# A change to a kernel

A Trainium2 kernel in Tile. Each change is traced through the code before it is run; then its result is given, and at the end why.

## The inputs

From the reference program:

~~~python
kernel_name = 'mk_gps_d1_gnn_r16_cd2c35'
~~~

The reference program's inputs, by name, type and shape:

~~~text
x: float32 [625, 1024]
src: int32 [20000]
dst: int32 [20000]
L0_gnn_W_self0: float32 [1024, 1024]
L0_gnn_W_neigh0: float32 [1024, 1024]
L0_gnn_b0: float32 [1024]
L0_gnn_W_self1: float32 [1024, 1024]
L0_gnn_W_neigh1: float32 [1024, 1024]
L0_gnn_b1: float32 [1024]
L0_mix_Wq: float32 [1024, 1024]
L0_mix_Wk: float32 [1024, 1024]
L0_mix_Wv: float32 [1024, 1024]
L0_mix_Wo: float32 [1024, 1024]
L0_mix_bo: float32 [1024]
L0_ffn_router_w: float32 [1024, 8]
L0_ffn_w1: float32 [8, 1024, 1024]
L0_ffn_w2: float32 [8, 1024, 1024]
L0_ffn_shared_gate_up: float32 [1024, 2048]
L0_ffn_shared_down: float32 [1024, 1024]
L0_ffn_shared_gate_w: float32 [1024, 1]
~~~

## The kernel

This version passes the check below. Parts that the changes do not touch are left out, as marked.

~~~python
from contextlib import ExitStack
import concourse.bass as bass
import concourse.tile as tile
from concourse import mybir
from concourse.bass import ds
from concourse._compat import with_exitstack
from concourse.masks import make_identity
F32 = mybir.dt.float32
F32R = mybir.dt.float32r
F16 = mybir.dt.float16
BF16 = mybir.dt.bfloat16
I32 = mybir.dt.int32
U32 = mybir.dt.uint32
AF = mybir.ActivationFunctionType
ALU = mybir.AluOpType
AX = mybir.AxisListType
N = 625
T = 125
NT = N // T
NP = N + 1
# ... lines 21 to 31 stand in the diff
OVB = 6
ROWS = REG + OVB * 128
# ... lines 34 to 40 stand in the diff
MAGIC = 1.5 * 2.0 ** 23
@with_exitstack
def gps_layer(ctx: ExitStack, tc: tile.TileContext, x, src, dst,
              ws0, wn0, b0, ws1, wn1, b1, wq, wk, wv, wo, bo,
              router_w, w1, w2, sgu, sdown, sgw, out):
    nc = tc.nc
    const = ctx.enter_context(tc.tile_pool(name="const", bufs=1))
    big = ctx.enter_context(tc.tile_pool(name="big", bufs=6))
    wts = ctx.enter_context(tc.tile_pool(name="wts", bufs=3))
    tmp = ctx.enter_context(tc.tile_pool(name="tmp", bufs=5))
    small = ctx.enter_context(tc.tile_pool(name="small", bufs=4))
    psum = ctx.enter_context(tc.tile_pool(name="psum", bufs=8, space=bass.MemoryType.PSUM))
    dram = ctx.enter_context(tc.tile_pool(name="dram", bufs=1, space=bass.MemoryType.DRAM))
    def slot_t(name, dt=F32R):
        t = big.tile([128, KT, NP], dt, name=name, tag="big")
        return t
    def slot_n(name, dt=F32):
        t = big.tile([128, NT, D], dt, name=name, tag="big")
        return t
    def bank(name="ps"):
        return psum.tile([128, 512], F32, name=name, tag="ps")
    def split(srcap, hi, lo, eng=None):
        return (nc.scalar.copy(hi, srcap), (eng or nc.vector).tensor_sub(lo, srcap, hi.bitcast(F32)))
    class Stream:
        def __init__(self, ahead, pair=None):
            self.pair, self.one, self.ready = pair, None, []
# ... lines 67 to 69 left out
        def add(self, ap):
            self.todo.append(ap)
        def load(self, upto):
            while self.loaded < min(upto, len(self.todo), self.stop or upto):
# ... lines 74 to 76 left out
                if self.one is not None:
                    r = self.one
                elif self.more is not None and self.loaded % 2:
                    r = self.more.tile([128, D], F32, name="wmore", tag="wmore", bufs=MORE)
                else:
                    r = wts.tile([128, D], F32, name="wraw", tag="wraw")
# ... lines 83 to 88 left out
        def next(self, eng=None):
            if self.ready:
                return self.ready.pop(0)
            i = self.used
            self.used += 1
            self.load(max(i + self.ahead, i + 1))
            ap = self.todo[i]
            r = self.raw.pop(i)
            if self.pair is not None:
                hi, lo = self.pair[:, i % 2, 0, :], self.pair[:, i % 2, 1, :]
            else:
                hi = wts.tile([128, D], F32R, name="whi", tag="whi")
                lo = wts.tile([128, D], F32R, name="wlo", tag="wlo")
            split(r, hi, lo, eng)
            b = ap.shape[2]
            return (hi.rearrange("p (a b) -> p a b", b=b), lo.rearrange("p (a b) -> p a b", b=b))
# ... lines 105 to 107 left out
    def rows_ap(w, half, u):
        return w.rearrange("(k p) n -> p k n", p=128)[:, 2 * u:2 * u + 2, half * 512:(half + 1) * 512]
    def row_aps(w):
        return [rows_ap(w, half, u) for half in range(2) for u in range(4)]
# ... lines 112 to 114 left out
    def add_ws(w, base=0):
        for o in range(KT):
            st.add(cols_ap(w, base + o))
    def add_ts(w):
        for ap in row_aps(w):
            st.add(ap)
# ... lines 121 to 128 left out
    for o in range(KT):
        st.add(cols_ap(sgu, o))
        st.add(cols_ap(sgu, KT + o))
    def turned_aps(w):
        return [rows_ap(w, half, u) for half, u in TURNED]
    turns, turn_v = None, {}
    def ranked(w, aps, r, i):
        if r not in turn_v:
            turn_v[r] = nc.sync.value_load(turns[0:1, r:r + 1], min_val=0, max_val=NE - 1)
        return aps(w[ds(turn_v[r], 1)].rearrange("e k n -> (e k) n"))[i]
    for r in RANKS:
        for w, aps in ((w1, pair_aps), (w2, row_aps)) if r < WIDE else ((w1, row_aps), (w2, turned_aps)):
            for i in range(8):
                st.add(lambda w=w, aps=aps, r=r, i=i: ranked(w, aps, r, i))
    st.stop = len(st.todo)
    add_ts(sdown)
    def ts_half(xh, xl, accs, first=True, last=True, step=None):
        for u in range(4):
            wh, wl = st.next()
            for t in range(NT):
                c = slice(t * T, (t + 1) * T)
                for k in range(2):
                    kt = 2 * u + k
                    f = first and kt == 0
                    s = last and kt == KT - 1
                    nc.tensor.matmul(accs[t][:T, :], xh[:, kt, c], wh[:, k, :], start=f, stop=False)
                    nc.tensor.matmul(accs[t][:T, :], xh[:, kt, c], wl[:, k, :], start=False, stop=False)
                    nc.tensor.matmul(accs[t][:T, :], xl[:, kt, c], wh[:, k, :], start=False, stop=s)
            if step:
                step(u)
    def ws_tile(xh, xl, accs, parts, last=True, w=None, step=None):
        wh, wl = w or st.next()
        for kt in range(KT):
            for (c0, n), ps in zip(parts, accs):
                c = slice(c0, c0 + n)
                s = last and kt == KT - 1
                nc.tensor.matmul(ps[:, :n], wh[:, kt, :], xh[:, kt, c], start=kt == 0, stop=False)
                nc.tensor.matmul(ps[:, :n], wh[:, kt, :], xl[:, kt, c], start=False, stop=False)
# ... lines 167 to 172 stand in the diff
    nc.vector.memset(warm, 1.0)
# ... lines 174 to 181 stand in the diff
    psw = bank("pswarm")
    for i in range(WARM):
        nc.tensor.matmul(psw, cold[:, :128], cold, start=i == 0, stop=i == WARM - 1)
    mid = edgep.tile([128, 1], F32, name="mid")
    nc.gpsimd.memset(mid, MAGIC)
    def stats(xt, mv, half=None, order=None):
        st6 = half if half is not None else small.tile([128, 2, 6], F32, name="bnst")
        for h in range(2):
            if half is None:
                order(nc.vector.bn_stats(st6[:T, h, :], xt[:, h * 512:(h + 1) * 512]))
        nc.vector.bn_aggr(mv, st6[:T])
    def inv_std(var, y, z, a):
        nc.vector.tensor_scalar(a, var, EPS, None, op0=ALU.add)
# ... lines 195 to 198 left out
        nc.vector.tensor_scalar(z, z, -0.5, 1.5, op0=ALU.mult, op1=ALU.add)
        nc.vector.tensor_mul(y, y, z)
    def normalise(eng, yt, xt, mean, y, z):
        if eng is nc.vector:
            nc.vector.tensor_scalar(yt, xt, mean, y, op0=ALU.subtract, op1=ALU.mult)
        else:
            nc.vector.scalar_tensor_tensor(z, mean, -1.0, y, op0=ALU.mult, op1=ALU.mult)
            nc.scalar.activation(yt, xt, AF.Identity, bias=z, scale=y)
    def by_k(nat):
        return nat.rearrange("p (c k) -> p k c", k=KT)
    def to_t(nat, t, hi, lo, order=None):
        for g in range(2):
            ps = bank("pst").rearrange("p (a b) -> p a b", b=128)
            for k in range(4):
                kt = 4 * g + k
                tr = nc.tensor.transpose(ps[:, k, :T], nat[:, kt], ident[:T, :T])
                if order:
                    order(tr)
            done = split(ps[:, :, :T], hi[:, 4 * g:4 * g + 4, t * T:(t + 1) * T],
                         lo[:, 4 * g:4 * g + 4, t * T:(t + 1) * T])
        return done
    def pad(*tiles):
        for t in tiles:
            nc.vector.memset(t[:, :, N:NP].bitcast(F32), 0.0)
    def recip(dsttile, a, scratch):
        nc.vector.reciprocal(dsttile, a)
        nc.vector.scalar_tensor_tensor(scratch, dsttile, -1.0, a, op0=ALU.mult, op1=ALU.mult)
        nc.vector.tensor_scalar(scratch, scratch, 2.0, None, op0=ALU.add)
# ... lines 227 to 233 stand in the diff
        keep(nc.sync.dma_start(xts[:T, t, :], x[t * T:(t + 1) * T, :]))
# ... lines 235 to 241 stand in the diff
    lnv = const.tile([128, NT, 2], F32, name="lnv")
    lnt = const.tile([128, 3, NT], F32, name="lnt")
    def first_stats(t):
        stats(xts[:T, t, :], lnv[:T, t, :], order=keep)
    def first_norm(a, b):
        inv_std(lnv[:T, a:b, 1], lnt[:T, 0, a:b], lnt[:T, 1, a:b], lnt[:T, 2, a:b])
        y, z = lnt[:T, 0, :], lnt[:T, 1, :]
        nc.vector.scalar_tensor_tensor(z[:, a:b], lnv[:T, a:b, 0], -1.0, y[:, a:b], op0=ALU.mult, op1=ALU.mult)
        for t in range(a, b):
            xt = xts[:T, t, :]
            if t % 2:
                nc.scalar.activation(xt, xt, AF.Identity, bias=z[:, t:t + 1], scale=y[:, t:t + 1])
            else:
# ... lines 255 to 271 stand in the diff
        first_norm(0, 2)
        first_stats(2)
# ... lines 274 to 281 stand in the diff
    def keys_back(o):
        ke = kbuf[:, o % 3, :N]
        for t0, n in ((0, 3), (3, 2)):
            ps = bank("pskt").rearrange("p (a b) -> p a b", b=128)
            for t in range(n):
                nc.tensor.transpose(ps[:T, t, :], ke[:, (t0 + t) * T:(t0 + t + 1) * T], ident)
            nc.scalar.copy(knat[:T, t0:t0 + n, o * 128:(o + 1) * 128], ps[:T, :n, :])
    def keys_exp(o):
        ke = kbuf[:, o % 3, :N]
        mx = small.tile([128, 2], F32, name="mx")
        nc.vector.reduce_max(mx[:, 0:1], ke, axis=AX.X)
        nc.vector.tensor_scalar(mx[:, 1:2], mx[:, 0:1], -1.0, None, op0=ALU.mult)
        nc.scalar.activation(ke, ke, AF.Exp, bias=mx[:, 1:2], accum_out=ksum[:, o:o + 1])
    wks, kps = {}, [None]
    def keys_step(s):
# ... lines 297 to 299 left out
        if s in (0, 2, 4):
            wks[o] = st.next(nc.gpsimd)
        if (o, i, h) == (1, 1, 0):
            wks[3] = st.next(nc.gpsimd)
        if i == 0 and h == 0 and 2 < o < 2 * KT - 1:
            wks[o + 1] = st.next(nc.gpsimd if o < KT else None)
        if h == 0:
            kps[0] = bank("psk")
        wh, wl = wks[o]
        c0, n = ((0, 2 * T), (2 * T, NP - 2 * T))[i] if o < 3 else PARTS[i]
        c, ps = slice(c0, c0 + n), kps[0]
        for kt in range(4 * h, 4 * h + 4):
            nc.tensor.matmul(ps[:, :n], wh[:, kt, :], xnh[:, kt, c], start=kt == 0, stop=False)
            nc.tensor.matmul(ps[:, :n], wh[:, kt, :], xnl[:, kt, c], start=False, stop=False)
            nc.tensor.matmul(ps[:, :n], wl[:, kt, :], xnh[:, kt, c], start=False, stop=kt == KT - 1)
        if h == 1:
            n = min(n, N - c0)
            if o < KT:
                nc.scalar.copy(kbuf[:, o % 3, c0:c0 + n], ps[:, :n])
            else:
                nc.scalar.activation(hself[:, o - KT, c0:c0 + n], ps[:, :n], AF.Identity,
                                     bias=b0t[:, o - KT:o - KT + 1])
    ks = [0]
    def keys_steps(n):
        for _ in range(n):
            k = ks[0]
            ks[0] += 1
            if 8 <= k < 4 * KT + 8 and k % 4 == 0:
                keys_exp((k - 8) // 4)
            if 12 <= k < 4 * KT + 12 and k % 4 == 0:
                keys_back((k - 12) // 4)
            if k < 8 * KT:
                keys_step(k)
    with tc.high_priority():
        keys_steps(4)
        first_stats(3)
        first_stats(4)
        first_norm(2, NT)
        first_turn(2, keep)
# ... lines 339 to 423 stand in the diff
    psb = bank("psb")
# ... lines 425 to 466 stand in the diff
            nc.tensor.transpose(ps[:, t, :T], degs[:T, 2, t0 + t:t0 + t + 1].to_broadcast([T, 128]), ident[:T, :T])
        nc.scalar.copy(dinv[:, t0 * T:(t0 + n) * T].rearrange("p (a b) -> p a b", b=T), ps[:, :n, :T])
    xsd = dram.tile([ROWS, D], F32, name="xsd")
    ysd = dram.tile([ROWS, D], F32, name="ysd")
    zt = const.tile([128, 256], F32, name="zt")
    zrows = [(xsd, r) for r in range(0, ROWS, 256)] + [(ysd, r) for r in range(REG, ROWS, 256)]
    def fill():
        for i, (buf, r) in enumerate(zrows):
            if i:
                nc.gpsimd.memset(zt, 0.0)
            else:
                nc.gpsimd.tensor_scalar(zt, hself[:, 7, :256], 0.0, 0.0, op0=ALU.max, op1=ALU.min)
            nc.gpsimd.dma_start(buf[r:r + 256, :].rearrange("(p a) (c d) -> p (a c) d", p=128, d=256),
                                zt[:, None, :].to_broadcast([128, 8, 256]))
    fill()
    qt = slot_t("qt", F32)
    def queries_back(half, t, q):
        qf = q.rearrange("p h d -> p (h d)")
        pt = bank("psqt").rearrange("p (a b) -> p a b", b=128)
        for k in range(4):
            nc.tensor.transpose(pt[:, k, :T], qf[:T, k * 128:(k + 1) * 128], ident[:T, :T])
        nc.scalar.copy(qt[:, 4 * half:4 * half + 4, t * T:(t + 1) * T], pt[:, :, :T])
    def queries(half, accs):
        for t in range(NT):
            ps = accs[t][:T, :].rearrange("p (h d) -> p h d", d=64)
            q = tmp.tile([128, 8, 64], F32, name="q", tag="tmp")
            qm = small.tile([128, 3, 8], F32, name="qm")
            nc.vector.reduce_max(qm[:T, 0, :], ps, axis=AX.X)
            nc.vector.tensor_tensor(q[:T], ps, qm[:T, 0, :, None].to_broadcast([T, 8, 64]), op=ALU.subtract)
            nc.scalar.activation(q[:T], q[:T], AF.Exp)
            nc.vector.reduce_sum(qm[:T, 0, :], q[:T], axis=AX.X)
            recip(qm[:T, 1, :], qm[:T, 0, :], qm[:T, 2, :])
# ... lines 499 to 522 stand in the diff
    for half in range(2):
        accs = [bank("psv") for _ in range(NT)]
        ts_half(xnh, xnl, accs, step=lambda u: values_step(half, u))
        vnat = vnat or slot_n("vnat")
        for t in range(NT):
            (nc.scalar.copy if t % 2 else nc.vector.tensor_copy)(
# ... lines 529 to 535 stand in the diff
        for t in range(NT):
            c = slice(o * 128, (o + 1) * 128)
            nc.tensor.matmul(ps[:, :128], knat[:T, t, c], vnat[:T, t, c], start=t == 0, stop=t == NT - 1)
# ... lines 539 to 544 stand in the diff
            n = min(n, N - c0)
            ps = bank("psa")
            nc.tensor.matmul(ps[:, :n], cbd[:, o, :], qt[:, o, c0:c0 + n], start=True, stop=True)
            split(ps[:, :n], aoh[:, o, c0:c0 + n], aol[:, o, c0:c0 + n])
    bsums = big.tile([128, 2, D], F32, name="bsums", tag="big")
    bsum = bsums[:, 0, :]
    nc.gpsimd.dma_start(bsum[:T], b1[None, :].to_broadcast([T, D]))
    nc.gpsimd.dma_start(bsums[:T, 1, :], bo[None, :].to_broadcast([T, D]))
    nc.gpsimd.tensor_add(bsum[:T], bsum[:T], bsums[:T, 1, :])
    accd = dram.tile([N, D], F32, name="accd")
    for half in range(2):
        hs = slice(half * 512, (half + 1) * 512)
        accs = [bank("pso") for _ in range(NT)]
        ts_half(aoh, aol, accs)
        for t in range(NT):
            xr = tmp.tile([128, 512], F32, name="xr", tag="tmp")
            nc.gpsimd.dma_start(xr[:T], x[t * T:(t + 1) * T, hs])
            nc.gpsimd.tensor_add(xr[:T], xr[:T], bsum[:T, hs])
            nc.vector.tensor_add(xr[:T], accs[t][:T, :], xr[:T])
            nc.gpsimd.dma_start(accd[t * T:(t + 1) * T, hs], xr[:T])
    def neighbours(xh, xl, gh, gl):
        for half in range(2):
            hs = slice(half * 512, (half + 1) * 512)
            accs = [bank("psg") for _ in range(NT)]
            ts_half(xh, xl, accs)
            for t in range(NT):
# ... lines 571 to 582 stand in the diff
        nc.vector.scalar_tensor_tensor(htl[:, o, :N], hr[:, :N], 0.0, hth[:, o, :N].bitcast(F32),
                                       op0=ALU.max, op1=ALU.subtract)
    hrs = None
    for group in ((0, 1, 2), (3, 4, 5), (6, 7)):
        accs = {o: [bank("psag") for _ in PARTS] for o in group}
        def part(o, s, g, a, start=False, stop=False):
            for (c0, n), ps in zip(PARTS, accs[o]):
                nc.tensor.matmul(ps[:, :n], g[:T, s, o * 128:(o + 1) * 128], a[:T, s, c0:c0 + n],
                                 start=start, stop=stop)
        for o in group:
            part(o, 0, g0h, ath, start=True)
# ... lines 594 to 604 stand in the diff
            for (c0, n), ps in zip(PARTS, accs[o]):
                c = slice(c0, min(c0 + n, N))
                nc.vector.tensor_mul(hr[:, c], ps[:, :min(n, N - c0)], dinv[:, c])
            nc.vector.tensor_add(hr[:, :N], hr[:, :N], hself[:, o, :N])
            nc.scalar.activation(hth[:, o, :N], hr[:, :N], AF.Relu)
# ... lines 610 to 613 left out
    g1h, g1l = slot_n("g1h", F32R), slot_n("g1l", F32R)
    neighbours(hth, htl, g1h, g1l)
    x2 = slot_n("x2")
    for half in range(2):
        hs = slice(half * 512, (half + 1) * 512)
        accs = [bank("psx") for _ in range(NT)]
        ts_half(hth, htl, accs)
# ... lines 621 to 626 stand in the diff
            to_t(by_k(xfn[:T, t, :]), t, xfh, xfl, tc.keep_in_program_order)
    def last_mean(group, before=(), after={}):
        accs = {t: [bank("psm") for _ in range(2)] for t in group}
        def mean(t, s, a, g, start=False, stop=False):
            for h in range(2):
                nc.tensor.matmul(accs[t][h][:T, :], a[:T, s, t * T:(t + 1) * T], g[:T, s, h * 512:(h + 1) * 512],
                                 start=start, stop=stop)
        for t in group:
            mean(t, 0, ath, g1h, start=True)
# ... lines 636 to 647 stand in the diff
                xh = x2[:T, t, h * 512:(h + 1) * 512]
                nc.vector.scalar_tensor_tensor(xh, accs[t][h][:T, :], degs[:T, 2, t:t + 1], xh,
                                               op0=ALU.mult, op1=ALU.add)
                nc.vector.bn_stats(xst[:T, t, h, :], xh)
            last_norm(t)
            turn(after.get(t, ()))
    xfh, xfl, xfn = slot_t("xfh"), slot_t("xfl"), slot_n("xfn")
    pad(xfh, xfl)
    def last_norm(t):
        stats(None, lnv[:T, t, :], xst[:, t])
        y, z, a = (lnt[:T, i, t:t + 1] for i in range(3))
        inv_std(lnv[:T, t, 1:2], y, z, a)
        normalise(nc.scalar if t < NT - 1 else nc.vector, by_k(xfn[:T, t, :]),
# ... lines 661 to 666 stand in the diff
    nc.gpsimd.memset(rwf, 0.0)
    nc.gpsimd.dma_start(rwf[:, :, 0:NE], router_w.rearrange("(k p) e -> p k e", p=128))
    nc.gpsimd.dma_start(rwf[:, :, NE:NE + 1], sgw.rearrange("(k p) e -> p k e", p=128))
    rwp = late.tile([128, KT, 2, 10], F32R, name="rwp")
    rwz = late.tile([128, KT, 2, 10], F32R, name="rwz")
    split(rwf, rwp[:, :, 0, :], rwp[:, :, 1, :])
    nc.gpsimd.memset(rwz.bitcast(F32), 0.0)
    nc.gpsimd.tensor_copy(rwz[:, :, 0, :], rwp[:, :, 0, :].bitcast(F32))
    lgt = late.tile([20, NP], F32, name="lgt")
    def logits():
        for c0, n in PARTS:
            ps = bank("psr")
            c = slice(c0, c0 + n)
# ... lines 680 to 683 left out
    SPARTS = ((0, 3 * T - 1), (3 * T - 1, NP - 3 * T + 1))
    def shared_mul(o, g, u):
        for i, (c0, n) in enumerate(SPARTS):
            n = min(n, N - c0)
            sx = tmp.tile([128, 3 * T], F32, name="sgt", tag="tmp")
            nc.scalar.activation(sx[:, :n], g[i][:, :n], AF.Silu)
            nc.vector.tensor_mul(sx[:, :n], sx[:, :n], u[i][:, :n])
            split(sx[:, :n], sth[:, o, c0:c0 + n], stl[:, o, c0:c0 + n])
    wg, wu = st.next(), st.next()
    ga, up = [bank("psga")], [bank("psup")]
    ws_tile(xfh, xfl, ga, SPARTS[:1], w=wg)
    turn((3,))
    ws_tile(xfh, xfl, up, SPARTS[:1], w=wu)
    to_t(by_k(xfn[:T, 4, :]), 4, xfh, xfl)
    ga.append(bank("psga"))
    up.append(bank("psup"))
# ... lines 700 to 705 left out
    nc.gpsimd.iota(it8, pattern=[[1, NE]], base=0, channel_multiplier=0,
                   allow_small_or_imprecise_dtypes=True)
    onesb = late.tile([128, 128], BF16, name="onesb")
    nc.vector.memset(onesb, 1.0)
    before = late.tile([128, 128], BF16, name="before")
    jp = late.tile([128, 128], F32, name="jp")
    nc.gpsimd.iota(jp, pattern=[[1, 128]], base=0, channel_multiplier=-1,
                   allow_small_or_imprecise_dtypes=True)
    nc.vector.tensor_scalar(before, jp, 0.0, None, op0=ALU.is_gt)
    def rt(name, *shape, dt=F32):
        return late.tile([128, *shape], dt, name=name)
    bc = lambda ap, n: ap[:, :, None].to_broadcast([T, NT, n])
    b8 = lambda ap: ap[:, None, :].to_broadcast([T, NT, NE])
# ... lines 719 to 723 left out
    def expert_load(row, blocks):
        xb = late.tile([128, 2, D], F32, name="xb")
        if blocks == 1:
            after_scatters(nc.gpsimd.dma_start(xb[:, 0, :], xsd[ds(row, 128), :]))
        else:
            for q in range(4):
                after_scatters(nc.gpsimd.dma_start(
                    xb[q * 32:(q + 1) * 32].rearrange("r b f -> r (b f)").rearrange("r (t f) -> r t f", f=256),
                    xsd[ds(row, 256), q * 256:(q + 1) * 256].rearrange("(t r) f -> r t f", r=32)))
        return xb
    def expert_in(xb, blocks):
        xs = big.tile([128, 2, KT, 128 * blocks], F32R, name="xs", tag="big")
        if blocks == 1:
            for g in range(2):
                ps = bank("psxt").rearrange("p (a b) -> p a b", b=128)
                for k in range(4):
                    nc.tensor.transpose(ps[:, k, :], by_k(xb[:, 0, :])[:, 4 * g + k], ident)
                split(ps, xs[:, 0, 4 * g:4 * g + 4, :], xs[:, 1, 4 * g:4 * g + 4, :])
        else:
            for b in range(2):
                rows = xb[:, b, :].rearrange("p (t c k) -> p t k c", k=KT, c=32)
                for g in range(2):
                    k = slice(4 * g, 4 * g + 4)
                    raw = tmp.tile([128, 4, 128], F32, name="raw", tag="tmp")
                    tc.keep_in_program_order(nc.vector.transpose(
                        raw.rearrange("p k (t r) -> p t k r", r=32), rows[:, :, k]))
                    split(raw, xs[:, 0, k, b * 128:(b + 1) * 128], xs[:, 1, k, b * 128:(b + 1) * 128], nc.gpsimd)
# ... lines 751 to 755 left out
    r8 = lambda ap, n=T: ap[:, None, :].to_broadcast([n, NE, NE])
    c8 = lambda ap, n=T: ap[:, :, None].to_broadcast([n, NE, NE])
    turns = rt("turns", NE, dt=I32)
    for o in range(1, KT):
        if o == 2:
            lg, lgl = rt("lg", NT, 10), rt("lgl", NT, 10)
            pst = bank("pslt").rearrange("p (t e) -> p t e", e=32)
            for t in range(NT):
                nc.tensor.transpose(pst[:T, t, :20], lgt[:20, t * T:(t + 1) * T], ident[:20, :20])
            nc.scalar.copy(lgl[:T], pst[:T, :NT, 10:20])
# ... lines 766 to 768 left out
            nc.vector.reduce_max(pm[:T], lg[:T, :, :NE], axis=AX.X)
            nc.vector.tensor_tensor(prob[:T], lg[:T, :, :NE], bc(pm[:T], NE), op=ALU.subtract)
            nc.scalar.activation(prob[:T], prob[:T], AF.Exp)
            nc.vector.reduce_sum(pm[:T], prob[:T], axis=AX.X)
            recip(pq[:T], pm[:T], pscr[:T])
            nc.vector.tensor_tensor(prob[:T], prob[:T], bc(pq[:T], NE), op=ALU.mult)
# ... lines 775 to 786 left out
            hot = rt("hot", NT, NE, dt=BF16)
            nc.vector.tensor_add(hot[:T], oh[0][:T], oh[1][:T])
        if o == 3:
# ... lines 790 to 805 left out
            base, cap = rt("base", NE), rt("cap", NE)
# ... lines 807 to 878 left out
        for half in range(2):
# ... lines 880 to 887 left out
        for b, acc in enumerate(accs):
# ... lines 889 to 897 left out
    def expert_narrow(row, xs, nxt, between=None):
        he = big.tile([128, 2, KT, 128], F32R, name="he", tag="big")
        s = [None, None]
        def turn(g):
# ... lines 902 to 905 left out
        for half in range(2):
            acc = bank("pse")
# ... lines 908 to 912 left out
            s[half] = tmp.tile([128, 512], F32, name="set", tag="tmp")
            nc.scalar.activation(s[half], acc, AF.Silu)
        r = between() if between else None
        accs = [bank("psy") for _ in range(2)]
        for i, (half, u) in enumerate(TURNED):
# ... lines 918 to 921 left out
        for half in range(2):
# ... lines 923 to 938 left out
    with tc.If(n_over > 0):
        with tc.For_i(0, n_over, 1) as j:
            ej = nc.values_load(oi[0:1, ds(j, 1)], min_val=0, max_val=NE - 1)
            row = REG + j * 128
# ... lines 943 to 956 left out
    for half in range(2):
        hs = slice(half * 512, (half + 1) * 512)
        accs = [bank("psz") for _ in range(NT)]
# ... lines 960 to 991 left out
~~~

## The check

Each version is built for the chip and then run in the instruction-level simulator with its race detector on. The run must end, and the outputs must be finite and agree with the reference within bounds. A version can fail by a data race, a semaphore race, a deadlock, NaN or inf, wrong values, a read of memory that it has not written, or a refusal by the build. The simulator fills memory that was never written with NaN and refuses most reads of bytes that still belong to an earlier tile. Tile gives a tile its slot at its first write; tiles of one tag take their slots in the order in which the code first writes them, while other ready work may be reordered; a deadlock over slots is found when the kernel is built.

## Change 1, to the kernel above

~~~diff
--- before.py
+++ after.py
@@ -21,11 +21,11 @@
 D = 1024
 KT = D // 128
 E = 20000
-SUB = 5
-NSUB = E // (T * SUB)
-GS = 6
-NG = -(-NSUB // GS)
+NG = 10
+CH = E // (T * NG)
+WIN = 128
 HW = 313
+RING = 22
 NE = 8
 WIDE = 6
 REG = 128 * (NE + WIDE)
@@ -34,7 +34,6 @@
 TURNED = [(half, 2 * g + u) for g in range(2) for half in range(2) for u in range(2)]
 RANKS = (0, 1, 2, 6, 3, 4, 5, 7)
 WARM = 20
-SW = 2
 MORE = 3
 PARTS = ((0, 314), (314, 312))
 EPS = 1e-5
@@ -167,6 +166,8 @@
                 nc.tensor.matmul(ps[:, :n], wl[:, kt, :], xh[:, kt, c], start=False, stop=s)
             if step:
                 step()
+    at_ctx = ExitStack()
+    atp = at_ctx.enter_context(tc.tile_pool(name="atp", bufs=1))
     edge_ctx = ExitStack()
     edgep = edge_ctx.enter_context(tc.tile_pool(name="edgep", bufs=1))
     warm = const.tile([1, 1], F32, name="warm")
@@ -174,8 +175,8 @@
     nc.scalar.activation(warm, warm, AF.Sqrt)
     ident = const.tile([128, 128], F32, name="ident")
     make_identity(nc, ident)
-    iota = edgep.tile([128, N], F16, name="iota")
-    nc.gpsimd.iota(iota, pattern=[[1, N]], base=0, channel_multiplier=0,
+    iota = edgep.tile([128, NP], F16, name="iota")
+    nc.gpsimd.iota(iota, pattern=[[1, NP]], base=0, channel_multiplier=0,
                    allow_small_or_imprecise_dtypes=True)
     cold = edgep.tile([128, 512], BF16, name="cold")
     nc.vector.memset(cold, 0.0)
@@ -227,7 +228,7 @@
         nc.vector.tensor_mul(dsttile, dsttile, scratch)
     xnh, xnl = slot_t("xnh"), slot_t("xnl")
     pad(xnh, xnl)
-    ei = big.tile([128, 2, SUB * T], I32, name="ei", tag="big")
+    ei = big.tile([128, 2, CH * T], I32, name="ei", tag="big")
     xts = big.tile([128, NT, D], F32, name="xts", tag="big")
     keep = tc.keep_in_program_order
     def load_x(t):
@@ -235,7 +236,7 @@
     for t in range(2):
         load_x(t)
     for i, e in enumerate((src, dst)):
-        keep(nc.sync.dma_start(ei[:NSUB, i, :], e.rearrange("(p c) -> p c", p=NSUB)))
+        keep(nc.sync.dma_start(ei[:NG, i, :], e.rearrange("(p c) -> p c", p=NG)))
     st.load(1)
     for t in range(2, NT):
         load_x(t)
@@ -255,17 +256,18 @@
                 nc.vector.tensor_scalar(xt, xt, lnv[:T, t, 0:1], y[:, t:t + 1], op0=ALU.subtract, op1=ALU.mult)
     def first_turn(t, order=None):
         return to_t(xts[:T, t, :].rearrange("p (k c) -> p k c", c=128), t, xnh, xnl, order)
-    edges = big.tile([128, 4, SUB * T], F32, name="edges", tag="big")
-    nc.scalar.copy(edges[:NSUB, 0:2, :], ei[:NSUB])
-    edt = edgep.tile([128, 2 * SUB, NSUB], F32, name="edt")
-    sval = edgep.tile([128, SUB, NSUB], F32, name="sval")
-    nval = edgep.tile([128, SUB, NSUB], F32, name="nval")
-    pse = bank("psed").rearrange("p (a b) -> p a b", b=NSUB)
-    for i in range(2 * SUB):
-        nc.tensor.transpose(pse[:T, i, :], edges[:NSUB, i // SUB, (i % SUB) * T:(i % SUB + 1) * T],
-                            ident[:NSUB, :NSUB])
-    nc.scalar.copy(edt[:T], pse[:T, :2 * SUB, :])
-    esrc, edst = edt[:T, :SUB, :], edt[:T, SUB:, :]
+    edges = big.tile([128, 2, CH * T], F32, name="edges", tag="big")
+    nc.scalar.copy(edges[:NG], ei[:NG])
+    edt = edgep.tile([128, 2 * CH, NG], F32, name="edt")
+    pse = bank("psed")[:, :2 * CH * NG].rearrange("p (a b) -> p a b", b=NG)
+    for i in range(2 * CH):
+        nc.tensor.transpose(pse[:T, i, :], edges[:NG, i // CH, (i % CH) * T:(i % CH + 1) * T], ident[:NG, :NG])
+    nc.scalar.copy(edt[:T], pse[:T])
+    esrc, edst = edt[:T, :CH, :], edt[:T, CH:, :]
+    psf = bank("psf")
+    nc.tensor.transpose(psf[:, :NG], edges[:NG, 1, 0:1].to_broadcast([NG, 128]), ident[:NG, :NG])
+    first_dst = edgep.tile([128, NG], F32, name="first_dst")
+    nc.scalar.copy(first_dst, psf[:, :NG])
     with tc.high_priority():
         for t in range(2):
             first_stats(t)
@@ -274,8 +276,8 @@
         for t in range(2):
             first_turn(t)
     shared = big.tile([128, 8 * NP], F32, name="shared", tag="big")
-    araw = shared[:, :NT * NP].rearrange("p (j s) -> p j s", s=NP)
-    kbuf = shared[:, NT * NP:].rearrange("p (i s) -> p i s", s=NP)
+    cnts = shared[:, :NG * NP // 2].bitcast(F16).rearrange("p (g s) -> p g s", s=NP)
+    kbuf = shared[:, 5 * NP:].rearrange("p (i s) -> p i s", s=NP)
     ksum = const.tile([128, KT], F32, name="ksum")
     krs = const.tile([128, KT], F32, name="krs")
     kscr = const.tile([128, KT], F32, name="kscr")
@@ -339,85 +341,56 @@
         keys_steps(2)
         first_turn(3, keep)
         last = first_turn(4, keep)
-    ext = const.tile([32, 8], F32, name="ext")
-    keep(nc.vector.reduce_max(ext[:NSUB, 0:1], edges[:NSUB, 1, :], axis=AX.X))
-    keep(nc.vector.tensor_reduce(ext[:NSUB, 1:2], edges[:NSUB, 1, :], axis=AX.X, op=ALU.min))
-    nc.vector.tensor_scalar(ext[:NSUB, 2:4], ext[:NSUB, 0:2], float(T), None, op0=ALU.is_ge)
-    for j in range(2, NT):
-        nc.vector.scalar_tensor_tensor(ext[:NSUB, 2:4], ext[:NSUB, 0:2], float(j * T), ext[:NSUB, 2:4],
-                                       op0=ALU.is_ge, op1=ALU.add)
-    hi, lo, gap, one = (ext[:NSUB, c:c + 1] for c in (2, 3, 4, 5))
-    nc.vector.tensor_sub(gap, hi, lo)
-    nc.vector.tensor_scalar(one, gap, 1.0, float(NT), op0=ALU.is_ge, op1=ALU.mult)
-    nc.vector.tensor_scalar(gap, gap, 2.0, float(2 * NT - 1), op0=ALU.is_ge, op1=ALU.mult)
-    nc.vector.scalar_tensor_tensor(one, one, lo, gap, op0=ALU.add, op1=ALU.max)
-    keep(nc.gpsimd.tensor_scalar(sval[:T], esrc, float(HW), None, op0=ALU.is_ge))
-    keep(nc.gpsimd.tensor_scalar(nval[:T], sval[:T], -float(HW), None, op0=ALU.mult))
-    keep(nc.gpsimd.tensor_add(esrc, esrc, nval[:T]))
-    keep(nc.gpsimd.tensor_scalar(sval[:T], sval[:T], 4095.0, 1.0, op0=ALU.mult, op1=ALU.add))
-    nsrc = edgep.tile([128, SUB, NSUB], F32, name="nsrc")
-    keep(nc.gpsimd.tensor_scalar(nsrc[:T], esrc, -1.0, None, op0=ALU.mult))
-    keep(nc.gpsimd.tensor_scalar(nval[:T], sval[:T], -1.0, None, op0=ALU.mult))
-    zeros = edgep.tile([128, 128], F16, name="zeros")
-    start = edgep.tile([128, HW], F16, name="start")
-    nc.gpsimd.memset(zeros, 0.0)
-    nc.gpsimd.memset(start, -16.0)
-    onesh = edgep.tile([128, 128], F16, name="onesh")
-    nc.gpsimd.memset(onesh, 1.0)
+    packed = edgep.tile([128, CH, NG], F32, name="packed")
+    second = edgep.tile([128, CH, NG], F32, name="second")
+    keep(nc.gpsimd.tensor_scalar(packed[:T], esrc, float(HW), None, op0=ALU.is_ge))
+    keep(nc.gpsimd.tensor_scalar(second[:T], packed[:T], -float(HW), None, op0=ALU.mult))
+    keep(nc.gpsimd.tensor_add(esrc, esrc, second[:T]))
+    keep(nc.gpsimd.tensor_scalar(packed[:T], packed[:T], 4095.0, 1.0, op0=ALU.mult, op1=ALU.add))
+    keep(nc.gpsimd.tensor_sub(edst, edst, first_dst[:T, None, :].to_broadcast([T, CH, NG])))
+    row = edgep.tile([128, 1], F32, name="row")
+    keep(nc.gpsimd.iota(row, pattern=[[0, 1]], base=0, channel_multiplier=1, allow_small_or_imprecise_dtypes=True))
+    wdst = edgep.tile([128, NG], F32, name="wdst")
+    keep(nc.gpsimd.tensor_scalar(wdst, first_dst, row, None, op0=ALU.add))
+    hot = big.tile([128, RING, WIN + HW + 1], F16, name="hot", tag="big")
+    spread_ctx = ExitStack()
+    spreadp = spread_ctx.enter_context(tc.tile_pool(name="spreadp", bufs=1))
+    spread_to = spreadp.tile([128, NG, NP], F16, name="spread_to")
+    def one_hot(h, dcol, i, g):
+        nc.vector.tensor_scalar(h[:T, :WIN], iota[:T, :WIN], dcol[:, i, g:g + 1], None, op0=ALU.is_equal)
+        nc.vector.tensor_scalar(h[:T, WIN:WIN + HW], iota[:T, :HW], esrc[:, i, g:g + 1], packed[:T, i, g:g + 1],
+                                op0=ALU.is_equal, op1=ALU.mult)
+    def count(ps, h, i):
+        nc.tensor.matmul(ps[:, :HW], h[:T, :WIN], h[:T, WIN:WIN + HW], start=i == 0, stop=i == CH - 1)
+    def unpack(ps, low, high):
+        ct = edgep.tile([128, HW], F32, name="ct", bufs=2)
+        nc.scalar.activation(ct, ps[:, :HW], AF.Identity, bias=mid, scale=2.0 ** -12)
+        nc.vector.tensor_scalar(high, ct, MAGIC, None, op0=ALU.subtract)
+        nc.vector.scalar_tensor_tensor(low, high, -4096.0, ps[:, :HW], op0=ALU.mult, op1=ALU.add)
+    def counts(g):
+        return cnts[:, g, :HW], cnts[:, g, HW:]
+    pa, made, counted = [None], [0], [0]
+    def one_hots(n):
+        for _ in range(n):
+            c = made[0]
+            if c < NG * CH:
+                made[0] += 1
+                one_hot(hot[:, c % RING, :], edst, c % CH, c // CH)
+    def count_chunks(n):
+        for _ in range(n):
+            c = counted[0]
+            if c == NG * CH:
+                return
+            counted[0] += 1
+            g, i = c // CH, c % CH
+            if i == 0:
+                pa[0] = bank("pa")
+            count(pa[0], hot[:, c % RING, :], i)
+            if i == CH - 1:
+                unpack(pa[0], *counts(g))
+                nc.vector.tensor_scalar(spread_to[:, g, :], iota, wdst[:, g:g + 1], None, op0=ALU.is_equal)
     with tc.high_priority():
-        keys_steps(5)
-        psl = bank("pssel")
-        keep(nc.tensor.transpose(psl[:1, :NSUB], ext[:NSUB, 5:6], ident[:NSUB, :NSUB]))
-        sel = const.tile([1, NSUB], I32, name="sel")
-        nc.vector.tensor_copy(sel, psl[:1, :NSUB])
-        keys_steps(1)
-    hotb = big.tile([128, 2 * SUB, N + HW], F16, name="hotb", tag="big")
-    hotc = edgep.tile([128, SUB, N + HW], F16, name="hotc")
-    pa = []
-    def hot(u, i):
-        if u % 3 == 2:
-            return hotc[:T, i, :]
-        return hotb[:T, u % 3 * SUB + i, :]
-    def one_hots(u):
-        for i in range(SUB):
-            ohd, ohs = hot(u, i)[:, :N], hot(u, i)[:, N:]
-            nc.vector.tensor_scalar(ohd, iota[:T], edst[:, i, u:u + 1], None, op0=ALU.is_equal)
-            v = sval[:T, i, u:u + 1]
-            if u > 1 and i in (2, 4):
-                ab = edgep.tile([128, HW], F16, name="ab", bufs=4)
-                nc.scalar.activation(ab[:T], iota[:T, :HW], AF.Abs, bias=nsrc[:T, i, u:u + 1])
-                nc.scalar.activation(ohs, ab[:T], AF.Relu, bias=v, scale=nval[:T, i, u:u + 1])
-            else:
-                eng = nc.gpsimd if u > 2 and i == 1 and u % 2 else nc.vector
-                eng.tensor_scalar(ohs, iota[:T, :HW], esrc[:, i, u:u + 1], v, op0=ALU.is_equal, op1=ALU.mult)
-    def count(u):
-        if u % GS == 0:
-            pa[:] = [bank("pa") for _ in range(NT)]
-            for j in range(NT):
-                nc.tensor.matmul(pa[j][:T, 511:], zeros[:T, :T], start[:T, :1], start=True, stop=False)
-        v = nc.tensor.value_load(sel[0:1, u:u + 1], min_val=0, max_val=2 * NT - 1)
-        for arm in tc.Switch({mybir.EngineType.PE: v}, 2 * NT):
-            for i in range(SUB):
-                h = hot(u, i)
-                for j in (arm,) if arm < NT else (arm - NT, arm - NT + 1) if arm < 2 * NT - 1 else range(NT):
-                    nc.tensor.matmul(pa[j][:T, :HW], h[:, j * T:(j + 1) * T], h[:, N:], start=False, stop=False)
-        if u % GS == GS - 1 or u == NSUB - 1:
-            for j in range(NT):
-                nc.tensor.matmul(pa[j][:T, :HW], onesh[:T, :T], start[:T], start=False, stop=True)
-            for j in range(NT):
-                ct = edgep.tile([128, 2, HW], F32, name="ct", bufs=4)
-                c1, c0 = ct[:T, 0, :], ct[:T, 1, :]
-                nc.scalar.activation(c1, pa[j][:T, :HW], AF.Identity, bias=mid[:T], scale=2.0 ** -12)
-                a0, a1 = araw[:T, j, :HW], araw[:T, j, HW:NP]
-                if u < GS:
-                    nc.vector.tensor_scalar(a1, c1, MAGIC, None, op0=ALU.subtract)
-                    nc.vector.tensor_scalar(c0, a1, -4096.0, 16.0 * T * NG, op0=ALU.mult, op1=ALU.add)
-                    nc.vector.tensor_add(a0, c0, pa[j][:T, :HW])
-                else:
-                    nc.vector.tensor_scalar(c1, c1, MAGIC, None, op0=ALU.subtract)
-                    nc.vector.scalar_tensor_tensor(c0, c1, -4096.0, pa[j][:T, :HW], op0=ALU.mult, op1=ALU.add)
-                    nc.gpsimd.tensor_add(a0, a0, c0)
-                    nc.gpsimd.tensor_add(a1, a1, c1)
+        keys_steps(6)
     b0n = const.tile([KT, 128], F32, name="b0n")
     nc.gpsimd.dma_start(b0n, b0.rearrange("(k p) -> k p", p=128))
     b0t = const.tile([128, KT], F32, name="b0t")
@@ -425,42 +398,91 @@
     nc.tensor.transpose(psb[:, :KT], b0n, ident[:KT, :KT])
     nc.vector.tensor_copy(b0t, psb[:, :KT])
     with tc.issue_after(last[0].ins), tc.issue_after(last[1].ins):
-        for u in range(3):
-            one_hots(u)
+        one_hots(RING - 4)
     knat = slot_n("knat")
     hself = slot_t("hself", F32)
-    for u in range(NSUB):
-        if 2 < u + 2 < NSUB:
-            one_hots(u + 2)
-        keys_steps(((1,1,2,2,1,1) if u < GS else (4, 2, 1, 1, 1, 1))[u % GS])
-        count(u)
     while ks[0] < 8 * KT:
         keys_steps(1)
-    edge_ctx.close()
-    at_ctx = ExitStack()
-    atp = at_ctx.enter_context(tc.tile_pool(name="atp", bufs=1))
+        one_hots(4)
+        count_chunks(4)
     ath = atp.tile([128, NT, NP], F32R, name="ath")
-    atl = atp.tile([128, NT, NP], F32R, name="atl")
     degs = const.tile([128, 4, NT], F32, name="degs")
-    def degrees():
-        for j in range(NT):
-            nc.vector.reduce_sum(degs[:T, 0, j:j + 1], araw[:T, j, :N], axis=AX.X)
+    two = const.tile([128, 2], F32R, name="two")
+    nc.vector.memset(two.bitcast(F32), 1.0)
+    def spread(s):
+        for c0 in (0, HW):
+            ps = bank("psat")
+            for g in range(NG):
+                nc.tensor.matmul(ps[:T, :HW], cnts[:, g, s * T:(s + 1) * T], spread_to[:, g, c0:c0 + HW],
+                                 start=g == 0, stop=g == NG - 1)
+            nc.scalar.copy(ath[:T, s, c0:c0 + HW], ps[:T, :HW])
+    def inverse_degrees():
         nc.vector.tensor_scalar(degs[:T, 1, :], degs[:T, 0, :], 1.0, None, op0=ALU.max)
         recip(degs[:T, 2, :], degs[:T, 1, :], degs[:T, 3, :])
-        nc.vector.reduce_max(degs[:T, 3, 0:1], degs[:T, 0, :], axis=AX.X)
-    many = const.tile([1, 1], I32, name="many")
-    dinv = const.tile([128, NP], F32, name="dinv")
-    def adjacency(j, s0, n):
-        ps = bank("psat").rearrange("p (a b) -> p a b", b=128)
-        for s in range(n):
-            nc.tensor.transpose(ps[:T, s, :T], araw[:T, j, (s0 + s) * T:(s0 + s + 1) * T], ident[:T, :T])
-        c = slice(j * T, (j + 1) * T)
-        split(ps[:T, :n, :T], ath[:T, s0:s0 + n, c], atl[:T, s0:s0 + n, c])
-    def most():
-        ps = bank("psdm")
-        nc.tensor.transpose(ps[:1, :T], degs[:T, 3, 0:1], ident[:T, :T])
-        nc.vector.reduce_max(degs[:1, 3, 1:2], ps[:1, :T], axis=AX.X)
-        nc.vector.tensor_scalar(many, degs[:1, 3, 1:2], 4096.0, None, op0=ALU.is_ge)
+    def degrees():
+        ps = bank("psdg")
+        for t in range(NT):
+            for s in range(NT):
+                nc.tensor.matmul(ps[:T, 2 * t:2 * t + 2], ath[:T, s, t * T:(t + 1) * T], two[:T],
+                                 start=s == 0, stop=s == NT - 1)
+        nc.vector.tensor_copy(degs[:T, 0, :], ps[:T, :2 * NT].rearrange("p (t k) -> p t k", k=2)[:, :, 0])
+        inverse_degrees()
+    rare = const.tile([1, 1], I32, name="rare")
+    def look():
+        nc.vector.reduce_sum(degs[:T, 3, 0:1], degs[:T, 0, :], axis=AX.X)
+        nc.vector.reduce_max(degs[:T, 3, 1:2], degs[:T, 0, :], axis=AX.X)
+        ps = bank("psdm").rearrange("p (a b) -> p a b", b=128)
+        for k in range(2):
+            nc.tensor.transpose(ps[:1, k, :T], degs[:T, 3, k:k + 1], ident[:T, :T])
+        few = const.tile([1, 2], F32, name="few")
+        nc.vector.reduce_sum(few[:, 0:1], ps[:1, 0, :T], axis=AX.X)
+        nc.vector.reduce_max(few[:, 1:2], ps[:1, 1, :T], axis=AX.X)
+        nc.vector.tensor_scalar(few[:, 0:1], few[:, 0:1], float(E), None, op0=ALU.is_lt)
+        nc.vector.scalar_tensor_tensor(rare, few[:, 1:2], 4096.0, few[:, 0:1], op0=ALU.is_ge, op1=ALU.add)
+    ard = dram.tile([NT * WIN, NP], F32, name="ard")
+    atd = dram.tile([N, NP], F32R, name="atd")
+    def recount():
+        acc = tmp.tile([128, NP], F32, name="acc", tag="tmp")
+        sep = tmp.tile([128, 2, HW], F32, name="sep", tag="tmp")
+        nc.vector.tensor_tensor(edst, edst, first_dst[:T, None, :].to_broadcast([T, CH, NG]), op=ALU.add)
+        with tc.For_i(0, NT, 1) as r:
+            nc.vector.memset(acc, 0.0)
+            for g in range(NG):
+                ps = bank("pa")
+                for i in range(CH):
+                    h = tmp.tile([128, WIN + HW + 1], F16, name="hrare", tag="tmp")
+                    one_hot(h, edst, i, g)
+                    count(ps, h, i)
+                unpack(ps, sep[:, 0, :], sep[:, 1, :])
+                nc.vector.tensor_add(acc, acc, sep.rearrange("p a s -> p (a s)"))
+            nc.gpsimd.dma_start(ard[ds(r * WIN, WIN), :], acc)
+            nc.vector.tensor_scalar(edst, edst, float(WIN), None, op0=ALU.subtract)
+        for j in range(NT):
+            aj = tmp.tile([128, NP], F32, name="aj", tag="tmp")
+            nc.gpsimd.dma_start(aj[:T], ard[j * T:(j + 1) * T, :])
+            for s0, n in ((0, 3), (3, 2)):
+                ps = bank("psat").rearrange("p (a b) -> p a b", b=128)
+                for s in range(n):
+                    nc.tensor.transpose(ps[:T, s, :T], aj[:T, (s0 + s) * T:(s0 + s + 1) * T], ident[:T, :T])
+                c = slice(j * T, (j + 1) * T)
+                al = tmp.tile([128, 3, T], F32R, name="al", tag="tmp")
+                split(ps[:T, :n, :T], ath[:T, s0:s0 + n, c], al[:T, :n, :])
+                for s in range(n):
+                    nc.gpsimd.dma_start(atd[(s0 + s) * T:(s0 + s + 1) * T, c], al[:T, s, :])
+        for t in range(NT):
+            pt = bank("psdt")
+            for s in range(NT):
+                al = tmp.tile([128, T + 1], F32R, name="al", tag="tmp")
+                nc.gpsimd.dma_start(al[:T, :T], atd[s * T:(s + 1) * T, t * T:(t + 1) * T])
+                nc.tensor.matmul(pt[:T, :2], ath[:T, s, t * T:(t + 1) * T], two[:T], start=s == 0, stop=False)
+                nc.tensor.matmul(pt[:T, :2], al[:T, :T], two[:T], start=False, stop=s == NT - 1)
+            nc.vector.tensor_copy(degs[:T, 0, t:t + 1], pt[:T, 0:1])
+        inverse_degrees()
+    def low_part(s):
+        al = tmp.tile([128, NP], F32R, name="al", tag="tmp")
+        nc.gpsimd.dma_start(al[:T, :N], atd[s * T:(s + 1) * T, :N])
+        nc.vector.memset(al[:T, N:NP].bitcast(F32), 0.0)
+        return al
     def inverse(t0, n):
         ps = bank("psd").rearrange("p (a b) -> p a b", b=128)
         for t in range(n):
@@ -499,24 +521,28 @@
             nc.vector.tensor_tensor(q[:T], q[:T], qm[:T, 1, :, None].to_broadcast([T, 8, 64]), op=ALU.mult)
             yield half, t, q
     accs = [bank("psq") for _ in range(NT)]
-    ts_half(xnh, xnl, accs)
+    ts_half(xnh, xnl, accs, step=lambda u: [spread(s) for s in ((0,), (1,), (2,), (3, 4))[u]])
     back = iter(list(queries(0, accs)))
+    def queries_step(u):
+        for a in (next(back, None), next(back, None)):
+            if a:
+                queries_back(*a)
+        if u == 0:
+            degrees()
+        elif u == 1:
+            look()
     accs = [bank("psq") for _ in range(NT)]
-    ts_half(xnh, xnl, accs, step=lambda u: [queries_back(*a) for a in (next(back, None), next(back, None)) if a])
+    ts_half(xnh, xnl, accs, step=queries_step)
     back = iter(list(queries(1, accs)))
-    degrees()
-    for a in (ath, atl):
-        nc.gpsimd.memset(a[:T, :, N:NP].bitcast(F32), 0.0)
-    turn = [(j, s0, n) for j in range(NT) for s0, n in ((0, 3), (3, 2))]
+    spread_ctx.close()
+    mid_ctx = ExitStack()
+    midp = mid_ctx.enter_context(tc.tile_pool(name="midp", bufs=1))
+    dinv = midp.tile([128, NP], F32, name="dinv")
     def values_step(half, u):
         if half == 0:
             for a in (next(back, None), next(back, None)):
                 if a:
                     queries_back(*a)
-            for a in turn[4 * u:4 * u + 4]:
-                adjacency(*a)
-        elif u == 1:
-            most()
         elif u > 1:
             inverse(*((0, 3), (3, 2))[u - 2])
     vnat = None
@@ -529,7 +555,7 @@
                 vnat[:T, t, half * 512:(half + 1) * 512], accs[t][:T, :])
     recip(krs, ksum, kscr)
     nc.vector.tensor_scalar(krs, krs, 0.125, None, op0=ALU.mult)
-    cbd = const.tile([128, KT, 128], F32, name="cbd")
+    cbd = midp.tile([128, KT, 128], F32, name="cbd")
     nc.gpsimd.memset(cbd, 0.0)
     for o in range(KT):
         ps = bank("psc")
@@ -539,6 +565,11 @@
         for h in range(2):
             r = slice(h * 64, (h + 1) * 64)
             nc.vector.tensor_scalar(cbd[r, o, r], ps[r, r], krs[r, o:o + 1], None, op0=ALU.mult)
+    rare_v = nc.values_load(rare[0:1, 0:1], min_val=0, max_val=2)
+    with tc.If(rare_v > 0, preferred_fallthrough_block=False):
+        recount()
+        inverse(0, 3)
+        inverse(3, 2)
     aoh, aol = slot_t("aoh"), slot_t("aol")
     for o in range(KT):
         for c0, n in PARTS:
@@ -571,12 +602,18 @@
                 split(accs[t][:T, :], gh[:T, t, hs], gl[:T, t, hs])
     g0h, g0l = slot_n("g0h", F32R), slot_n("g0l", F32R)
     neighbours(xnh, xnl, g0h, g0l)
-    many_v = nc.tensor.value_load(many[0:1, 0:1], min_val=0, max_val=1)
-    def lows(emit, both):
-        for arm in tc.Switch({mybir.EngineType.PE: many_v}, 2):
-            both()
-            if arm:
-                emit()
+    with tc.If(rare_v > 0, preferred_fallthrough_block=False):
+        for s in range(NT):
+            al = low_part(s)
+            for o in range(KT):
+                for c0, n in PARTS:
+                    ps = bank("pslo")
+                    c = slice(c0, min(c0 + n, N))
+                    nc.tensor.matmul(ps[:, :n], g0h[:T, s, o * 128:(o + 1) * 128], al[:T, c0:c0 + n],
+                                     start=True, stop=True)
+                    lt = tmp.tile([128, NP], F32, name="lt", tag="tmp")
+                    nc.vector.tensor_mul(lt[:, c], ps[:, :min(n, N - c0)], dinv[:, c])
+                    nc.vector.tensor_add(hself[:, o, c], hself[:, o, c], lt[:, c])
     hth, htl = slot_t("hth"), slot_t("htl")
     pad(hth, htl)
     def hidden_low(o, hr):
@@ -594,11 +631,6 @@
         for o in group:
             part(o, 0, g0l, ath)
             for s in range(1, NT):
-                if (o, s) == (group[0], SW):
-                    lows(lambda: [part(i, j, g0h, atl) for i in group for j in range(NT)],
-                         lambda: [part(o, j, g, ath) for j in range(1, SW) for g in (g0h, g0l)])
-                if o == group[0] and s < SW:
-                    continue
                 part(o, s, g0h, ath)
                 part(o, s, g0l, ath, stop=s == NT - 1)
             hr = tmp.tile([128, NP], F32, name="hr", tag="tmp")
@@ -621,6 +653,16 @@
         for t in range(NT):
             nc.gpsimd.dma_start(x2[:T, t, hs], accd[t * T:(t + 1) * T, hs])
             nc.vector.tensor_add(x2[:T, t, hs], accs[t][:T, :], x2[:T, t, hs])
+    with tc.If(rare_v > 0, preferred_fallthrough_block=False):
+        for s in range(NT):
+            al = low_part(s)
+            for t in range(NT):
+                for half in range(2):
+                    hs = slice(half * 512, (half + 1) * 512)
+                    ps = bank("pslo")
+                    nc.tensor.matmul(ps[:T, :], al[:T, t * T:(t + 1) * T], g1h[:T, s, hs], start=True, stop=True)
+                    nc.vector.scalar_tensor_tensor(x2[:T, t, hs], ps[:T, :], degs[:T, 2, t:t + 1], x2[:T, t, hs],
+                                                   op0=ALU.mult, op1=ALU.add)
     xst = const.tile([128, NT, 2, 6], F32, name="xst")
     def turn(tiles):
         for t in tiles:
@@ -636,12 +678,8 @@
         for t in group:
             mean(t, 0, ath, g1l)
             for s in range(1, NT):
-                if (t, s) == (group[0], SW):
-                    lows(lambda: [mean(i, j, atl, g1h) for i in group for j in range(NT)],
-                         lambda: [mean(t, j, ath, g) for j in range(1, SW) for g in (g1h, g1l)])
+                if (t, s) == (group[0], 2):
                     turn(before)
-                if t == group[0] and s < SW:
-                    continue
                 mean(t, s, ath, g1h)
                 mean(t, s, ath, g1l, stop=s == NT - 1)
             for h in range(2):
@@ -661,6 +699,8 @@
                   x2[:T, t, :].rearrange("p (k c) -> p k c", k=KT), lnv[:T, t, 0:1], y, z)
     last_mean((0, 1, 2))
     last_mean((3, 4), (0,), {3: (1, 2)})
+    mid_ctx.close()
+    edge_ctx.close()
     at_ctx.close()
     late = ctx.enter_context(tc.tile_pool(name="late", bufs=1))
     rwf = late.tile([128, KT, 10], F32, name="rwf")
~~~

### Trace

1. Hunks in order.
- Constants: NG=10, CH=20000//1250=16, WIN=128, RING=22; SUB, NSUB, GS and SW go.
- `atp` opens before `edgep`; `iota` widens to 626 columns.
- `ei` and `edges` become [.,2,2000] (tag big), with 10 rows loaded.
- `edt` is [128,32,10]; `pse` takes 320 columns of a bank; `psf` and `first_dst` are new.
- `shared` is split into `cnts` (F16, 10x626) and `kbuf`.
- Ring tile `hot` (big), `spreadp`/`spread_to`, and `packed`, `second`, `row`, `wdst` replace `hotb`, `hotc`, `ext` and `sel`.
- The key loop interleaves `one_hots(4)` and `count_chunks(4)`.
- `spread`, `degrees`, `look`, `recount` and `low_part` replace the transposes, `atl` and `many`.
- `dinv` and `cbd` move to `midp`; three `tc.If` blocks replace the PE switches; the pools close later.

2. Edge layout. `e.rearrange("(p c) -> p c", p=NG)` gives 2000 columns, equal to CH*T = 16*125. Transpose i=0 reads src columns 0..124, i=15 reads 1875..1999, and i=16 begins dst. Outputs are ten columns each, 320 in all, inside 512. `psf` transposes a broadcast [10,128] into [128,10], so all 128 partitions of `first_dst` are written. The copy to `edt` covers [:T] only, and every later use is [:T].

3. Views of `shared`. It holds 5008 words. `cnts` uses NG*NP//2 = 3130 words, which is 6260 halves = 10*626. `kbuf` starts at 5*626 = 3130 and holds 1878 = 3*626. The two do not overlap.

4. Does the ring overwrite an unread chunk? First `one_hots(RING - 4)` makes chunks 0..17. The high-priority key steps are 4+2+6 = 12, so the loop runs k=12..63, 52 trips. Trip 1 makes 18..21 (slots 18..21) and counts 0..3. Trip 2 makes 22..25 in slots 0..3, whose matmuls are already traced, so the write-after-read is tracked. A middle trip, 20, makes 94..97 and counts 76..79, still 18 apart. Making ends at 160 in trip 36, counting in trip 40. All ten groups finish before the loop ends, so the ring closes.

5. Key steps inside that loop. k=12 calls `keys_back(0)`, which needs `knat`, created just before. `b0t` is written before k=32. `keys_exp(0)` at k=8 falls in the earlier six and needs only `kbuf`. These hold.

6. Are the packed counts exact? Each group has 2000 edges, so low and high counts are at most 2000 and the packed sum at most 8,192,000 < 2^24. `unpack` rounds ps/4096 with MAGIC; the remainder 2000/4096 is below 0.5, so high is right. ScalarE applies scale and bias as one fused step with one rounding, as the Trainium skill's ScalarE page says. F16 holds integers to 2048 exactly, so storing low and high in `cnts` loses nothing.

7. Could unwritten rows reach `spread`? `count` writes [128,313] because h[:T, :WIN] has 128 columns, so every `cnts` row is filled: low in 0..312, high in 313..625. `spread_to[:, g, :]` is written for all 128 rows and 626 columns. With `wdst` = first_dst + p, row p of group g lands on its own destination. A row aimed at column 625 has count zero, and larger ones match nothing. c0 = 0 and 313 cover all 626 columns of `ath`, so the removed pad memset is replaced by computed zeros.

8. What if the ten windows miss edges? `look` sums the degrees and raises `rare` when the sum is below 20000, or when a degree reaches 4096. `rare` is at most 2, matching `max_val=2`. Ordered dst at average density spans about 63 nodes per group, inside 128. Otherwise `recount` runs.

9. `degrees`. The five accumulation groups share one bank in 2-column slices, and each completes before the next start. The PSUM page says a start clears bits, not data, so finished columns survive. `two` is memset whole and read [:T]. Its even width gives two equal columns, of which column 0 is read. `look` reuses degs row 3 only after `inverse_degrees` has consumed it as scratch.

10. Slots of tag big, in first-write order: xnh, xnl, ei, xts, edges, shared fill six. `hot` can take the slot of `ei`, dead after its copy. `knat` and `hself` take those of `edges` and `xts`. `qt` is first written in `queries_step`, after counting, so `hot` is free. `vnat` follows the spreads, so `shared` is free. `aoh` and `aol` follow the last reads of `knat` and `vnat`, and `bsums` follows `qt`. No tile waits on a later one. `hot` is 22*442*2 = 19448 B, within the 20480 B slot.

11. PSUM. During the first query half five `psq` are open and each `psat` closes by itself, leaving three to rotate. The second half adds `psqt`, `psdg` and `psdm`, each evacuated at once. In the key loop only one `psk` and one `pa` stay open, plus short transposes. No circular wait appears.

12. Space. New edgep is near 7.4 KB, atp 12520 B, spreadp 12520 B: about 32.5 KB. The old edgep was near 29.5 KB, with dinv and cbd (6600 B) also in const. The new peak is lower by about 3.6 KB. `midp` (6600 B) fits where `spreadp` (12520 B) stood. Closes run spread, mid, edge, at, in nesting order.

13. The rare path. `recount` restores `edst`, then five windows of 128 cover 640 rows of `ard`. In its `For_i` the tmp tiles are `acc`, `sep` and rotating `hrare`: two held, three slots left of five. DMAs into F32R tiles go out on `nc.gpsimd`; the DMA page allows casts only there, so either reading is legal. `ard` is written in full rows before `aj` reads, and `atd` receives all 25 blocks before `low_part`. Columns N:NP of `al` are memset. `acc` is first written inside `For_i` but also last read there, so no value crosses the back edge. How the builder places it is unseen.

14. New operands. The `tensor_sub` on GpSimd and `wdst` touch only SBUF. `scalar_tensor_tensor(low, high, ..., ps)` has one PSUM input. PE reads F16 against F16 in `count` and `spread`. SBUF F16 writes at column 313 are element-aligned, which the SBUF page permits.

15. Removed switches. `part` and `mean` now run s=1..4 plainly, with start at s=0 and stop at s=4, and nothing skips s=1. `turn(before)` stays at s=2. The old list `turn` and names `SW`, `atl` and `many` have no printed reader left. The later rebinding of `hot` comes after the last ring use.

16. Weighing. The riskiest new access is the ring reuse at `hot[:, c % RING, :]`, closed by the count trailing the making by at most 22 chunks. Next is F16 storage, closed by 2000 < 2048. What remains is the builder's treatment of long multi-engine `If` blocks, which no printed line contradicts. The forecast is a pass.

Verdict before the run: it passes the check (chance of passing: 82 in 100).

### Result

The version passed the check.

## Why change 1 passed

A near version deadlocked:

~~~text
DeadlockException: Deadlock detected!
Tile pa_2497 (needed by I-2480, BassTileConditionalBlock from kernel.py::535) is waiting for a slot of tag 'ps' of pool 'psum' (bufs=8); only 5 of that tag's slots are held (by psq_2245, psq_2246, psq_2247, psq_2248, psq_2249), but this control-flow block can't start until as many are free as its body uses.
Tile qm_3460 (needed by I-3461, InstTensorReduce from kernel.py::514) is waiting for a slot of tag 'qm' (without tag= or offset=, a tile's tag is its name) of pool 'small' (bufs=4); all of that tag's slots are held by qm_3416, qm_3427, qm_3438, qm_3449.
[cut]
~~~

From that version to this one:

~~~diff
--- before.py
+++ after.py
@@ -354,5 +354,7 @@
     keep(nc.gpsimd.tensor_scalar(wdst, first_dst, row, None, op0=ALU.add))
     hot = big.tile([128, RING, WIN + HW + 1], F16, name="hot", tag="big")
-    spread_to = edgep.tile([128, NG, NP], F16, name="spread_to")
+    spread_ctx = ExitStack()
+    spreadp = spread_ctx.enter_context(tc.tile_pool(name="spreadp", bufs=1))
+    spread_to = spreadp.tile([128, NG, NP], F16, name="spread_to")
     def one_hot(h, dcol, i, g):
         nc.vector.tensor_scalar(h[:T, :WIN], iota[:T, :WIN], dcol[:, i, g:g + 1], None, op0=ALU.is_equal)
@@ -532,9 +534,6 @@
     accs = [bank("psq") for _ in range(NT)]
     ts_half(xnh, xnl, accs, step=queries_step)
-    rare_v = nc.values_load(rare[0:1, 0:1], min_val=0, max_val=2)
-    with tc.If(rare_v > 0, preferred_fallthrough_block=False):
-        recount()
-    edge_ctx.close()
     back = iter(list(queries(1, accs)))
+    spread_ctx.close()
     mid_ctx = ExitStack()
     midp = mid_ctx.enter_context(tc.tile_pool(name="midp", bufs=1))
@@ -567,4 +566,9 @@
             r = slice(h * 64, (h + 1) * 64)
             nc.vector.tensor_scalar(cbd[r, o, r], ps[r, r], krs[r, o:o + 1], None, op0=ALU.mult)
+    rare_v = nc.values_load(rare[0:1, 0:1], min_val=0, max_val=2)
+    with tc.If(rare_v > 0, preferred_fallthrough_block=False):
+        recount()
+        inverse(0, 3)
+        inverse(3, 2)
     aoh, aol = slot_t("aoh"), slot_t("aol")
     for o in range(KT):
@@ -697,4 +701,5 @@
     last_mean((3, 4), (0,), {3: (1, 2)})
     mid_ctx.close()
+    edge_ctx.close()
     at_ctx.close()
     late = ctx.enter_context(tc.tile_pool(name="late", bufs=1))
~~~

The place most likely to break is `with tc.If(rare_v > 0, preferred_fallthrough_block=False):` around `recount()`, because its body allocates `pa`, `psat` and `psdt` banks from tag `ps`, which has eight slots. The message gives the deciding rule: a control-flow block cannot start until as many slots are free as its body uses.

The near version put the block straight after the second `ts_half(xnh, xnl, accs, step=queries_step)`. Five `psq` banks then held results that only the later `queries(1, accs)` reads. Three slots were free, which the message shows was too few, and the reader that would release the five stood behind the block. The `qm_3460` wait is likely a consequence; the cut message does not print the whole chain.

Here `back = iter(list(queries(1, accs)))` precedes the block. It also stands after the `psv` copies and after `nc.vector.tensor_scalar(cbd[r, o, r], ...)` has read each `psc`. Every earlier bank thus has its last reader before the block and can be released.

The move delays `recount()` past the first `dinv` computation, so `inverse(0, 3)` and `inverse(3, 2)` are repeated inside it. Dropping the early `edge_ctx.close()` keeps `edst`, `iota` and `first_dst` allocated for it. The simulator pass does not establish that the rare branch was taken, so it does not establish that the values of that branch are right.

On a chip. No chip run of this version is shown, and a pass in the simulator leaves that open.

The trace in hindsight. The forecast was right. Steps 4, 6 and 10 carry the ring, count and `big` slot reasoning. Step 11 counts five `psq` and three free slots, but never applies them to a conditional block; step 16 leaves that to "the builder's treatment of long multi-engine `If` blocks". The result settles that doubt for building only.

Step 12 is false: "The old edgep was near 29.5 KB" should be 28,516 bytes from the printed tiles, so "lower by about 3.6 KB" should be about 2.6 KB (35,116 against 32,468 bytes).

Step 5 rests on left-out lines of `keys_step` for "before k=32". Step 13 left the builder's `For_i` placement unseen; the build accepted it. Its "no value crosses the back edge" holds for `acc` but not for `edst`, which is lowered by `WIN` at the end of each pass and read in the next. Step 10 names `ei` before `xts` in first-write order, but the first two `load_x(t)` calls write `xts` before the DMAs into `ei`; with six slots free for the first six tiles this changes nothing.

To carry over. When a change adds a `tc.If` whose body allocates PSUM tiles, count the slots still held at its position by tiles whose last reader comes after the block, and compare the free remainder with what the whole body uses.
